# A change to a kernel

A Trainium2 kernel in Tile for eight cores. Each change is traced through the code before it is run; then its result is given, and at the end why.

## The inputs

From the reference program:

~~~python
kernel_name = 'mk_seq_preln_d2_jaxref_r8_4b84d8'
~~~

The reference program's inputs, by name, type and shape, before any split over the cores:

~~~text
L0_attn_in_features: bfloat16 [16, 256, 128]
L0_attn_Wq: bfloat16 [128, 128]
L0_attn_Wk: bfloat16 [128, 128]
L0_attn_Wv: bfloat16 [128, 128]
L0_attn_Wo: bfloat16 [128, 128]
L0_ffn_router_w: bfloat16 [128, 8]
L0_ffn_router_b: bfloat16 [8]
L0_ffn_w1: bfloat16 [8, 128, 512]
L0_ffn_b1: bfloat16 [8, 512]
L0_ffn_w2: bfloat16 [8, 512, 128]
L0_ffn_b2: bfloat16 [8, 128]
L1_attn_wq: bfloat16 [64, 128]
L1_attn_wk: bfloat16 [64, 128]
L1_attn_wv: bfloat16 [64, 128]
L1_attn_wo: bfloat16 [128, 64]
L1_ffn_w_gate: bfloat16 [128, 8]
L1_ffn_b_gate: bfloat16 [8]
L1_ffn_W1: bfloat16 [8, 128, 512]
L1_ffn_b1: bfloat16 [8, 512]
L1_ffn_W2: bfloat16 [8, 512, 128]
L1_ffn_b2: bfloat16 [8, 128]
~~~

## The kernel

This version passes the check below. Lines that stand in the diff are not repeated here, as marked.

~~~python
import math
from concourse import bass, mybir
from concourse.masks import make_identity
BF = mybir.dt.bfloat16
F32 = mybir.dt.float32
OP = mybir.AluOpType
AF = mybir.ActivationFunctionType
AX = mybir.AxisListType
EPS = 1e-5
def input_shard_spec():
    return {"L0_attn_in_features": (("core_a", "core_b", "hbm"), None, None)}
def kernel(tc, ins, outs):
    nc = tc.nc
    out = outs[0]
    V, S, P, T = nc.vector, nc.scalar, nc.gpsimd, nc.tensor
    with (
        tc.tile_pool(name="const", bufs=1) as cp,
        tc.tile_pool(name="work", bufs=2) as wp,
        tc.tile_pool(name="hp", bufs=8) as hp,
        tc.tile_pool(name="slow", bufs=1) as sp,
        tc.psum_pool(name="psum", bufs=1) as pp,
# ... lines 22 to 50 stand in the diff
        nc.sync.dma_start(out=xin[:, 0], in_=xsrc[:, 0])
        ldw(0)
        ldw(1)
        ldw(2)
        nc.sync.dma_start(out=xin[:, 1], in_=xsrc[:, 1])
        ldw(3)
        ident = cp.tile([128, 128], BF, name="ident")
        make_identity(nc, ident[:])
        cmask = cp.tile([128, 128], BF, name="cmask")
        P.memset(cmask[:], 3.0e38)
        P.affine_select(out=cmask[:], in_=cmask[:], compare_op=OP.is_ge, fill=0.0, base=0, pattern=[[1, 128]], channel_multiplier=-1)
        gm = cp.tile([128, 4], F32, name="gm")
        V.tensor_reduce(out=gm[:], in_=ident[:].rearrange("p (g j d) -> p j g d", g=4, j=4), axis=AX.XY, op=OP.add)
        idm = cp.tile([128, 4, 128], BF, name="idm")
        for j in range(4):
            S.activation(out=idm[:, j, :], in_=ident[:], func=AF.Copy, scale=gm[:, j:j + 1])
        epst = cp.tile([128, 1], F32, name="epst")
        P.memset(epst[:], EPS)
        names = [
            dict(rw="L0_ffn_router_w", rb="L0_ffn_router_b", w1="L0_ffn_w1", b1="L0_ffn_b1", w2="L0_ffn_w2", b2="L0_ffn_b2"),
            dict(rw="L1_ffn_w_gate", rb="L1_ffn_b_gate", w1="L1_ffn_W1", b1="L1_ffn_b1", w2="L1_ffn_W2", b2="L1_ffn_b2"),
        ]
        W1, W0b, W1p, W2, B2, RW = [], [], [], [], [], []
        lw = cp.tile([64, 3, 128], BF, name="lw")
        lwo = cp.tile([128, 64], BF, name="lwo")
        for l in range(2):
            n = names[l]
            rw = cp.tile([128, 8], BF, name=f"rw{l}")
            rw0 = cp.tile([128, 8], BF, name=f"rw0_{l}")
            b2 = cp.tile([8, 128], BF, name=f"b2_{l}")
            w1 = cp.tile([128, 8, 512], BF, name=f"w1_{l}")
            w0b = cp.tile([128, 8, 512], BF, name=f"w0b_{l}")
            w1p = cp.tile([128, 8, 512], BF, name=f"w1p_{l}")
            w2 = cp.tile([128, 8, 4, 128], BF, name=f"w2_{l}")
            P.memset(w0b[0:1].rearrange("p e h -> p (e h)").bitcast(F32), 0.0)
            P.memset(rw0[0:1], 0.0)
            for hh in range(2):
                es = slice(hh * 4, hh * 4 + 4)
                nc.sync.dma_start(out=w0b[1:128, es, :], in_=ins[n["w1"]][es, 0, :].unsqueeze(0).to_broadcast([127, 4, 512]))
                if hh == 0:
                    nc.sync.dma_start(out=rw[1:128], in_=ins[n["rw"]][1:128, :])
                    nc.sync.dma_start(out=rw0[1:128], in_=ins[n["rw"]][0:1, :].to_broadcast([127, 8]))
                    nc.sync.dma_start(out=rw[0:1], in_=ins[n["rb"]][:].unsqueeze(0))
                nc.sync.dma_start(out=w1[1:128, es, :], in_=ins[n["w1"]][es, 1:128, :].rearrange("e d h -> d e h"))
                nc.sync.dma_start(out=w1[0:1, es, :], in_=ins[n["b1"]][es, :].unsqueeze(0))
            nc.sync.dma_start(out=b2[:], in_=ins[n["b2"]][:, :])
            for hh in range(2):
                es = slice(hh * 4, hh * 4 + 4)
                nc.sync.dma_start(out=w2[:, es, :, :], in_=ins[n["w2"]][es, :, :].rearrange("e (p c) d -> p e c d", c=4))
            if l == 0:
                for i, nn in enumerate(("wq", "wk", "wv")):
                    nc.sync.dma_start(out=lw[:, i, :], in_=ins["L1_attn_" + nn][:, :])
                nc.sync.dma_start(out=lwo[:], in_=ins["L1_attn_wo"][:, :])
            W1.append(w1); W0b.append(w0b); W1p.append(w1p); W2.append(w2); B2.append(b2); RW.append((rw, rw0))
        wT = cp.tile([128, 3, 128], BF, name="wT")
        wqT = cp.tile([128, 4, 128], BF, name="wqT")
        def prep_w():
# ... lines 108 to 114 stand in the diff
                    V.tensor_copy(out=wT[:, 0:2], in_=tp[:, 0:2])
            S.copy(out=wT[:, 2], in_=tp[:, 2])
        lwoT = cp.tile([64, 128], BF, name="lwoT")
        AB = cp.tile([128, 2, 128], BF, name="AB")
        def prep_l1():
            tp2 = mbank([64, 128], BF, "lwotp")
            T.transpose(out=tp2[:], in_=lwo[:], identity=ident[:])
            V.tensor_copy(out=lwoT[:], in_=tp2[:])
            abp = mbank([128, 2, 128], F32, "abp")
            T.matmul(abp[:, 0, :], lhsT=lw[:, 0, :], rhs=lw[:, 1, :], start=True, stop=True)
            T.matmul(abp[:, 1, :], lhsT=lw[:, 2, :], rhs=lwoT[:], start=True, stop=True)
            V.tensor_copy(out=AB[:, 0, :], in_=abp[:, 0, :])
            V.tensor_scalar(out=AB[:, 1, :], in0=abp[:, 1, :], scalar1=float((3.0 / 64.0) ** 0.5), scalar2=None, op0=OP.mult)
        flb = []
        RWp = [cp.tile([128, 2, 8], BF, name=f"rhl{l}") for l in range(2)]
        def after(i, j):
            tc.add_manual_dep(i.ins, j.ins.name, mybir.DependencyInfo(mybir.DependencyClass.NoSync, mybir.DependencyReason.DATA), reason="order")
        def prep_e(l, anchor):
            for e in range(8):
                i = (V if l == 0 and e % 2 else P).tensor_tensor(out=W1p[l][:, e, :], in0=W1[l][:, e, :], in1=W0b[l][:, e, :], op=OP.subtract)
                after(i, anchor)
            rw, rw0 = RW[l]
            rf = cp.tile([128, 8], F32, name=f"rf{l}")
            hl = RWp[l]
            P.tensor_tensor(out=rf[:], in0=rw[:], in1=rw0[:], op=OP.subtract)
# ... lines 140 to 194 stand in the diff
        base = cp.tile([128, 1], F32, name="base")
# ... lines 196 to 422 stand in the diff
~~~

## The check

Each version is built for the chip and then run in the instruction-level simulator with its race detector on. The run must end, and the outputs must be finite and agree with the reference within bounds. A version can fail by a data race, a semaphore race, a deadlock, NaN or inf, wrong values, a read of memory that it has not written, or a refusal by the build. The simulator fills memory that was never written with NaN and refuses most reads of bytes that still belong to an earlier tile. Tile gives a tile its slot at its first write; tiles of one tag take their slots in the order in which the code first writes them, while other ready work may be reordered; a deadlock over slots is found when the kernel is built.

## Change 1, to the kernel above

~~~diff
--- before.py
+++ after.py
@@ -22,29 +22,28 @@
         tc.block(schedule_with_timeline_sim=True),
     ):
         cur = [0]
-        def bank(name):
-            return pp.tile([128, 512], F32, name=name, tag="sc", bufs=3)
-        bcnt = [0]
-        def bank2(name):
-            bcnt[0] += 1
-            if bcnt[0] % 5 in (1, 3):
-                return pp.tile([128, 512], F32, name=name, tag="h", bufs=2)
-            return bank(name)
+        def bank(name, shape=(128, 512), dt=F32):
+            return pp.tile(list(shape), dt, name=name, tag="b", bufs=2)
+        def opbank():
+            return pp.tile([128, 512], F32, name="op", tag="op", bufs=1)
         hcnt = [0]
-        def hbank(name, wide):
+        def hbank(wide):
             hcnt[0] += 1
-            if wide and hcnt[0] % 2:
-                return pp.tile([128, 512], F32, name=name, tag="sc", bufs=3)
-            return pp.tile([128, 512], F32, name=name, tag="h", bufs=2)
-        def ybank(name):
-            return pp.tile([128, 2, 128], F32, name=name, tag="y", bufs=1)
+            k = hcnt[0] % 5 if wide else 0
+            if k in (1, 3):
+                return bank("h")
+            if k == 4:
+                return opbank()
+            return pp.tile([128, 512], F32, name="h", tag="h", bufs=2)
+        def ybank():
+            return pp.tile([128, 128], F32, name="yp", tag="y", bufs=1)
         def mbank(shape, dt, name):
-            return pp.tile(shape, dt, name=name, tag=f"m{cur[0]}", bufs=1)
+            return pp.tile(shape, dt, name=name, tag=f"m{cur[0] % 2}", bufs=1)
         def wt(shape, dt, name, bufs=1):
             return wp.tile(shape, dt, name=name, tag=f"{name}_{cur[0]}", bufs=bufs)
         S.preload_act_table_set("natural_log_exp_and_others")
         xin = cp.tile([128, 2, 2, 128], BF, name="xin")
-        xsrc = ins["L0_attn_in_features"][:, :, :].rearrange("s (p b) d -> p s b d", b=2)
+        xsrc = ins["L0_attn_in_features"][:, :, :].rearrange("s (b p) d -> p s b d", b=2)
         wqkvo = cp.tile([128, 4, 128], BF, name="wqkvo")
         def ldw(i):
             nc.sync.dma_start(out=wqkvo[:, i, :], in_=ins["L0_attn_" + ("Wq", "Wk", "Wv", "Wo")[i]][:, :])
@@ -108,7 +107,7 @@
             qp = bank("wqp")
             T.matmul(qp[:], lhsT=wqkvo[:, 0, :], rhs=idm[:].rearrange("p j c -> p (j c)"), start=True, stop=True)
             S.copy(out=wqT[:].rearrange("p j c -> p (j c)"), in_=qp[:])
-            tp = pp.tile([128, 3, 128], BF, name="wtp", tag="sc", bufs=3)
+            tp = bank("wtp", (128, 3, 128), BF)
             for i in range(3):
                 T.transpose(out=tp[:, i, :], in_=wqkvo[:, 1 + i, :], identity=ident[:])
                 if i == 1:
@@ -140,55 +139,42 @@
             P.tensor_copy(out=hl[:, 0, :], in_=rf[:])
             P.tensor_tensor(out=hl[:, 1, :], in0=rf[:], in1=hl[:, 0, :], op=OP.subtract)
         def ln(src, name, ones):
-            st = wt([128, 2, 6], F32, name=name + "st")
-            mv = wt([128, 2, 2], F32, name=name + "mv")
-            ve = wt([128, 2], F32, name=name + "ve")
+            st = wt([128, 6], F32, name=name + "st")
+            mv = wt([128, 2], F32, name=name + "mv")
             rs = wt([128, 2], F32, name=name + "rs")
-            xh = wt([128, 2, 128], BF, name=name)
-            for b in range(2):
-                V.bn_stats(out=st[:, b, :], in_=src[:, b, :])
-                V.bn_aggr(out=mv[:, b, :], in_=st[:, b, :])
-            S.activation(out=ve[:], in_=mv[:, :, 1], func=AF.Ln, bias=epst[:, 0:1])
-            S.activation(out=rs[:], in_=ve[:], func=AF.Exp, scale=-0.5)
+            xh = wt([128, 128], BF, name=name)
+            V.bn_stats(out=st[:], in_=src)
+            V.bn_aggr(out=mv[:], in_=st[:])
+            S.activation(out=rs[:, 0:1], in_=mv[:, 1:2], func=AF.Ln, bias=epst[:, 0:1])
+            S.activation(out=rs[:, 1:2], in_=rs[:, 0:1], func=AF.Exp, scale=-0.5)
             if ones:
-                P.memset(xh[:, :, 0:1], 1.0)
+                P.memset(xh[:, 0:1], 1.0)
             lo = 1 if ones else 0
-            for b in range(2):
-                V.tensor_scalar(out=xh[:, b, lo:], in0=src[:, b, lo:], scalar1=mv[:, b, 0:1], scalar2=rs[:, b:b + 1], op0=OP.subtract, op1=OP.mult)
+            V.tensor_scalar(out=xh[:, lo:], in0=src[:, lo:], scalar1=mv[:, 0:1], scalar2=rs[:, 1:2], op0=OP.subtract, op1=OP.mult)
             return xh
-        def tr(xh, name, inter=False):
-            t = mbank([128, 2, 128], BF, name + "p")
-            for b in range(2):
-                T.transpose(out=t[:, b, :], in_=xh[:, b, :], identity=ident[:])
-            xT = wt([128, 256], BF, name=name)
-            if inter:
-                V.tensor_copy(out=xT[:].rearrange("p (t b) -> p b t", b=2), in_=t[:])
-            else:
-                V.tensor_copy(out=xT[:], in_=t[:].rearrange("p b t -> p (b t)"))
+        def tr(xh, name):
+            t = mbank([128, 128], BF, name + "p")
+            T.transpose(out=t[:], in_=xh[:], identity=ident[:])
+            xT = wt([128, 128], BF, name=name)
+            V.tensor_copy(out=xT[:], in_=t[:])
             return xT
-        def pre0(s):
-            x0 = xin[:, s]
+        def pre0(s, b):
+            x0 = xin[:, s, b, :]
             xh = ln(x0, "xh1", False)
-            xT = tr(xh, "xT1", True)
-            kv = mbank([128, 4, 128], F32, "kv")
-            T.matmul(kv[:, 0:2, :].rearrange("p b t -> p (b t)"), lhsT=wT[:, 0, :], rhs=xT[:], start=True, stop=True)
-            kT = wt([128, 256], BF, name="kT")
-            V.tensor_copy(out=kT[:], in_=kv[:, 0:2, :].rearrange("p b t -> p (b t)"))
-            qm = wt([128, 4, 256], BF, name="qm")
-            for jj in range(2):
-                qp = bank2("qp")
-                for j in range(2):
-                    T.matmul(qp[:, 256 * j:256 * j + 256], lhsT=wqT[:, 2 * jj + j, :], rhs=xT[:], start=True, stop=True)
-                dst = qm[:, 2 * jj:2 * jj + 2, :].rearrange("p j t -> p (j t)")
-                if jj == 0:
-                    S.copy(out=dst, in_=qp[:])
-                else:
-                    V.tensor_copy(out=dst, in_=qp[:])
-            for b in range(2):
-                T.matmul(kv[:, 2 + b, :], lhsT=xT[:, b * 128:(b + 1) * 128], rhs=wT[:, 1, :], start=True, stop=True)
-            va = wt([128, 2, 16, 9], BF, name="va")
-            P.memset(va[:, :, :, 8:9], 1.0)
-            anc = V.tensor_copy(out=va[:, :, :, 0:8], in_=kv[:, 2:4, :].rearrange("p b (h d) -> p b h d", d=8))
+            xT = tr(xh, "xT1")
+            kv = mbank([128, 2, 128], F32, "kv")
+            T.matmul(kv[:, 0, :], lhsT=wT[:, 0, :], rhs=xT[:], start=True, stop=True)
+            kT = wt([128, 128], BF, name="kT")
+            V.tensor_copy(out=kT[:], in_=kv[:, 0, :])
+            qp = bank("qp")
+            for j in range(4):
+                T.matmul(qp[:, 128 * j:128 * j + 128], lhsT=wqT[:, j, :], rhs=xT[:], start=True, stop=True)
+            qm = wt([128, 4, 128], BF, name="qm")
+            S.copy(out=qm[:].rearrange("p j t -> p (j t)"), in_=qp[:])
+            T.matmul(kv[:, 1, :], lhsT=xT[:], rhs=wT[:, 1, :], start=True, stop=True)
+            va = wt([128, 16, 9], BF, name="va")
+            P.memset(va[:, :, 8:9], 1.0)
+            anc = V.tensor_copy(out=va[:, :, 0:8], in_=kv[:, 1, :].rearrange("p (h d) -> p h d", d=8))
             return x0, kT, qm, va, anc
         ones = cp.tile([128, 1], BF, name="ones")
         P.memset(ones[:], 1.0)
@@ -196,227 +182,241 @@
         P.memset(base[:], float(math.exp(1.0 / 8.0 ** 0.5)))
         neg1 = cp.tile([128, 1], F32, name="neg1")
         P.memset(neg1[:], -1.0)
-        def fallback(op, rc, ov, kT, qm, va, oT):
-            w = wt([128, 2, 16], BF, name="w")
-            V.tensor_tensor(out=w[:], in0=ov[:, :, :, 8], in1=rc[:], op=OP.add)
-            T.matmul(op[0:1, 320:352], lhsT=ones[:], rhs=w[:].rearrange("p b h -> p (b h)"), start=True, stop=True)
-            fl = wt([1, 32], F32, name="fl")
+        def fallback(op, rc, ov, kTs, qm, vas, oT):
+            w = wt([128, 16], BF, name="w")
+            V.tensor_tensor(out=w[:], in0=ov[:, :, 8], in1=rc[:], op=OP.add)
+            T.matmul(op[0:1, 200:216], lhsT=ones[:], rhs=w[:], start=True, stop=True)
+            fl = wt([1, 16], F32, name="fl")
             fs = wt([1, 1], F32, name="fs")
-            fi = V.tensor_scalar(out=fl[:], in0=op[0:1, 320:352], scalar1=1e20, scalar2=0.0, op0=OP.is_lt, op1=OP.add, accum_out=fs[:])
-            if cur[0] == 1:
-                flb.append(fi)
+            fi = V.tensor_scalar(out=fl[:], in0=op[0:1, 200:216], scalar1=1e20, scalar2=0.0, op0=OP.is_lt, op1=OP.add, accum_out=fs[:])
+            flb.append(fi)
             bits = P.value_load(fs[0:1, 0:1].bitcast(mybir.dt.int32))
-            with tc.If(bits != 0x42000000):
-                slow(kT, qm, va, oT)
-        def slow(kT, qm, va, oT):
+            return bits
+        def slow(kTs, qm, vas, oT):
             n = cur[0]
-            qd = nc.dram_tensor(f"qd{n}", [128, 256], BF)
-            kd = nc.dram_tensor(f"kd{n}", [128, 256], BF)
-            qs = sp.tile([128, 256], BF, name="qs", tag="qs")
+            nb = len(kTs)
+            qd = nc.dram_tensor(f"qd{n}", [128, 128], BF)
+            kd = nc.dram_tensor(f"kd{n}", [128, nb, 128], BF)
+            qs = sp.tile([128, 128], BF, name="qs", tag="qs")
             P.tensor_tensor(out=qs[:], in0=qm[:, 0, :], in1=qm[:, 1, :], op=OP.add)
             P.tensor_tensor(out=qs[:], in0=qs[:], in1=qm[:, 2, :], op=OP.add)
             P.tensor_tensor(out=qs[:], in0=qs[:], in1=qm[:, 3, :], op=OP.add)
             P.dma_start(out=qd[:, :], in_=qs[:])
-            P.dma_start(out=kd[:, :], in_=kT[:])
             kt = sp.tile([128, 2, 128], BF, name="kt", tag="kt")
-            for b in range(2):
+            for kb in range(nb):
+                P.dma_start(out=kd[:, kb, :], in_=kTs[kb][:])
                 for c in range(0, 128, 32):
-                    P.dma_start(out=kt[:, b, c:c + 32], in_=kd[c:c + 32, b * 128:(b + 1) * 128].rearrange("c k -> k c"))
+                    P.dma_start(out=kt[:, kb, c:c + 32], in_=kd[c:c + 32, kb, :].rearrange("c k -> k c"))
             for hg in range(2):
-                qb = sp.tile([128, 64, 256], BF, name="qb", tag="qb")
-                P.dma_start(out=qb[:], in_=qd[hg * 64:hg * 64 + 64, :].unsqueeze(0).to_broadcast([128, 64, 256]))
-                sc = sp.tile([128, 2, 8, 256], F32, name="sc", tag="ssc")
-                tmp = sp.tile([128, 8, 256], F32, name="tmp", tag="tmp")
-                m2 = sp.tile([2, 8, 256], F32, name="m2", tag="m2")
+                qb = sp.tile([128, 64, 128], BF, name="qb", tag="qb")
+                P.dma_start(out=qb[:], in_=qd[hg * 64:hg * 64 + 64, :].unsqueeze(0).to_broadcast([128, 64, 128]))
+                sc = sp.tile([128, 2, 8, 128], F32, name="sc", tag="ssc")
+                tmp = sp.tile([128, 8, 128], F32, name="tmp", tag="tmp")
+                m2 = sp.tile([2, 8, 128], F32, name="m2", tag="m2")
                 big = qb[:].rearrange("p a q -> p (a q)").bitcast(F32).rearrange("p (i h q) -> p i h q", i=4, h=8)
                 mx = big[0:1, 0:2]
                 tm2 = big[:, 2]
-                for kb in range(2):
+                for kb in range(nb):
                     for d in range(8):
-                        kv = kt[:, kb, hg * 64 + d:hg * 64 + 64:8].unsqueeze(2).to_broadcast([128, 8, 256])
+                        kv = kt[:, kb, hg * 64 + d:hg * 64 + 64:8].unsqueeze(2).to_broadcast([128, 8, 128])
                         P.tensor_tensor(out=(sc[:, kb] if d == 0 else tmp[:]), in0=qb[:, d::8, :], in1=kv, op=OP.mult)
                         if d:
                             P.tensor_tensor(out=sc[:, kb], in0=sc[:, kb], in1=tmp[:], op=OP.add)
-                    P.affine_select(out=sc[:, kb], in_=sc[:, kb], compare_op=OP.is_ge, fill=-1e30, base=-128 * kb, pattern=[[0, 8], [1, 256]], channel_multiplier=-1)
+                    if kb == nb - 1:
+                        P.affine_select(out=sc[:, kb], in_=sc[:, kb], compare_op=OP.is_ge, fill=-1e30, base=0, pattern=[[0, 8], [1, 128]], channel_multiplier=-1)
                     P.tensor_reduce(out=(m2, tmp)[kb][0:1], in_=sc[:, kb], axis=AX.C, op=OP.max)
-                P.dma_start(out=m2[1:2], in_=tmp[0:1])
-                P.tensor_reduce(out=mx[:, 0], in_=m2[:], axis=AX.C, op=OP.max)
+                if nb == 2:
+                    P.dma_start(out=m2[1:2], in_=tmp[0:1])
+                P.tensor_reduce(out=mx[:, 0], in_=m2[0:nb], axis=AX.C, op=OP.max)
                 P.partition_broadcast(tmp[:].rearrange("p h q -> p (h q)"), mx[:, 0].rearrange("p h q -> p (h q)"))
-                for kb in range(2):
+                for kb in range(nb):
                     P.tensor_tensor(out=sc[:, kb], in0=sc[:, kb], in1=tmp[:], op=OP.subtract)
-                    P.tensor_tensor(out=sc[:, kb].rearrange("p h q -> p (h q)"), in0=base[:].to_broadcast([128, 2048]), in1=sc[:, kb].rearrange("p h q -> p (h q)"), op=OP.pow)
-                orow = sp.tile([1, 8, 256], BF, name="orow", tag="orow")
+                    P.tensor_tensor(out=sc[:, kb].rearrange("p h q -> p (h q)"), in0=base[:].to_broadcast([128, 1024]), in1=sc[:, kb].rearrange("p h q -> p (h q)"), op=OP.pow)
+                orow = sp.tile([1, 8, 128], BF, name="orow", tag="orow")
                 for d in (8, 0, 1, 2, 3, 4, 5, 6, 7):
-                    for kb in range(2):
-                        vv = va[:, kb, hg * 8:hg * 8 + 8, d].unsqueeze(2).to_broadcast([128, 8, 256])
+                    for kb in range(nb):
+                        vv = vas[kb][:, hg * 8:hg * 8 + 8, d].unsqueeze(2).to_broadcast([128, 8, 128])
                         P.tensor_tensor(out=(tmp[:], tm2)[kb], in0=sc[:, kb], in1=vv, op=OP.mult)
-                    P.tensor_tensor(out=tmp[:], in0=tmp[:], in1=tm2, op=OP.add)
+                    if nb == 2:
+                        P.tensor_tensor(out=tmp[:], in0=tmp[:], in1=tm2, op=OP.add)
                     P.tensor_reduce(out=mx[:, 0 if d == 8 else 1], in_=tmp[:], axis=AX.C, op=OP.add)
                     if d == 8:
-                        P.tensor_tensor(out=mx[:, 0], in0=mx[:, 0], in1=neg1[0:1, :].unsqueeze(2).to_broadcast([1, 8, 256]), op=OP.pow)
+                        P.tensor_tensor(out=mx[:, 0], in0=mx[:, 0], in1=neg1[0:1, :].unsqueeze(2).to_broadcast([1, 8, 128]), op=OP.pow)
                     else:
                         P.tensor_tensor(out=orow[:], in0=mx[:, 1], in1=mx[:, 0], op=OP.mult)
                         P.dma_start(out=oT[hg * 64 + d:hg * 64 + 64:8, :], in_=orow[:])
-        def heads0(x0, kT, qm, va, anc):
-            op = mbank([128, 512], F32, "op")
-            ov = op[:, 0:288].rearrange("p (b h d) -> p b h d", b=2, h=16)
+        def heads0(b, x0, kTs, qm, vas):
+            op = opbank()
+            ov = op[:, 0:144].rearrange("p (h d) -> p h d", h=16)
             for j in range(4):
-                pt = wt([128, 4, 384], BF, name="pt", bufs=2)
-                scs = []
-                for g in range(4):
-                    sc = bank2("sc")
-                    r = slice(32 * g, 32 * g + 32)
-                    T.matmul(sc[:, 0:256], lhsT=kT[r, 0:128], rhs=qm[r, j, :], start=True, stop=True)
-                    T.matmul(sc[:, 256:384], lhsT=kT[r, 128:256], rhs=qm[r, j, 128:256], start=True, stop=True)
-                    scs.append(sc)
-                for g in range(4):
-                    S.activation(out=pt[:, g, :], in_=scs[g][:, 0:384], func=AF.Exp, scale=float(1.0 / 8.0 ** 0.5))
-                for g in range(4):
-                    dg = pt[:, g, :].rearrange("p (t q) -> p t q", q=128)[:, 0:3:2, :]
-                    if g != 3:
+                if b == 0:
+                    sc = bank("sc")
+                    for g in range(4):
+                        r = slice(32 * g, 32 * g + 32)
+                        T.matmul(sc[:, 128 * g:128 * g + 128], lhsT=kTs[0][r, :], rhs=qm[r, j, :], start=True, stop=True)
+                    pt = wt([128, 4, 128], BF, name="pt", bufs=2)
+                    S.activation(out=pt[:].rearrange("p g q -> p (g q)"), in_=sc[:], func=AF.Exp, scale=float(1.0 / 8.0 ** 0.5))
+                    V.tensor_tensor(out=pt[:], in0=pt[:], in1=cmask[:].unsqueeze(1).to_broadcast([128, 4, 128]), op=OP.min)
+                    for g in range(4):
+                        T.matmul(ov[:, 4 * g + j, :], lhsT=pt[:, g, :], rhs=vas[0][:, 4 * g + j, :], start=True, stop=True)
+                    continue
+                for gg in range(2):
+                    sc = bank("sc")
+                    sv = sc[:].rearrange("p (g k q) -> p g k q", g=2, k=2)
+                    for gi in range(2):
+                        r = slice(64 * gg + 32 * gi, 64 * gg + 32 * gi + 32)
+                        for kb in range(2):
+                            T.matmul(sv[:, gi, kb, :], lhsT=kTs[kb][r, :], rhs=qm[r, j, :], start=True, stop=True)
+                    pt = wt([128, 2, 2, 128], BF, name="pt", bufs=3)
+                    S.activation(out=pt[:].rearrange("p g k q -> p (g k q)"), in_=sc[:], func=AF.Exp, scale=float(1.0 / 8.0 ** 0.5))
+                    dg = pt[:, :, 1, :]
+                    if gg == 0:
                         P.affine_select(out=dg, in_=dg, compare_op=OP.is_ge, fill=0.0, base=0, pattern=[[0, 2], [1, 128]], channel_multiplier=-1)
                     else:
                         V.tensor_tensor(out=dg, in0=dg, in1=cmask[:].unsqueeze(1).to_broadcast([128, 2, 128]), op=OP.min)
-                for g in range(4):
-                    h = 4 * g + j
-                    T.matmul(ov[:, 0, h, :], lhsT=pt[:, g, 0:128], rhs=va[:, 0, h, :], start=True, stop=True)
-                    T.matmul(ov[:, 1, h, :], lhsT=pt[:, g, 128:256], rhs=va[:, 0, h, :], start=True, stop=False)
-                    T.matmul(ov[:, 1, h, :], lhsT=pt[:, g, 256:384], rhs=va[:, 1, h, :], start=False, stop=True)
-            rc = wt([128, 2, 16], F32, name="rc")
-            V.reciprocal(out=rc[:], in_=ov[:, :, :, 8])
-            o = wt([128, 2, 128], BF, name="o")
-            V.tensor_tensor(out=o[:].rearrange("p b (h d) -> p b h d", d=8), in0=ov[:, :, :, 0:8], in1=rc[:].unsqueeze(3).to_broadcast([128, 2, 16, 8]), op=OP.mult)
+                    for gi in range(2):
+                        h = 4 * (2 * gg + gi) + j
+                        for kb in range(2):
+                            T.matmul(ov[:, h, :], lhsT=pt[:, gi, kb, :], rhs=vas[kb][:, h, :], start=(kb == 0), stop=(kb == 1))
+            rc = wt([128, 16], F32, name="rc")
+            V.reciprocal(out=rc[:], in_=ov[:, :, 8])
+            bits = fallback(op, rc, ov, kTs, qm, vas, None)
+            o = wt([128, 128], BF, name="o")
+            V.tensor_tensor(out=o[:].rearrange("p (h d) -> p h d", d=8), in0=ov[:, :, 0:8], in1=rc[:].unsqueeze(2).to_broadcast([128, 16, 8]), op=OP.mult)
             oT = tr(o, "oT")
-            fallback(op, rc, ov, kT, qm, va, oT)
-            wo = mbank([128, 2, 128], F32, "wop")
-            for b in range(2):
-                T.matmul(wo[:, b, :], lhsT=oT[:, b::2], rhs=wT[:, 2, :], start=True, stop=True)
-            x1 = wt([128, 2, 128], F32, name="x1")
+            with tc.If(bits != 0x41800000):
+                slow(kTs, qm, vas, oT)
+            wo = mbank([128, 128], F32, "wop")
+            T.matmul(wo[:], lhsT=oT[:], rhs=wT[:, 2, :], start=True, stop=True)
+            x1 = wt([128, 128], F32, name="x1")
             V.tensor_tensor(out=x1[:], in0=wo[:], in1=x0, op=OP.add)
             return x1
         def route(l, x):
-            xh = ln(x, f"xf{l}", True)
+            xh = ln(x[:], f"xf{l}", True)
             xT = tr(xh, f"xfT{l}")
-            lg = mbank([128, 2, 8], F32, "lg")
-            for b in range(2):
-                T.matmul(lg[:, b, :], lhsT=xT[:, b * 128:(b + 1) * 128], rhs=RWp[l][:, 0, :], start=True, stop=False)
-                T.matmul(lg[:, b, :], lhsT=xT[:, b * 128:(b + 1) * 128], rhs=RWp[l][:, 1, :], start=False, stop=True)
-            nm = wt([128, 2], F32, name="nm")
-            E = wt([128, 2, 8], F32, name="E")
-            sm = wt([128, 2], F32, name="sm")
-            gb = wt([128, 2, 8], BF, name="gb")
+            lg = mbank([128, 8], F32, "lg")
+            for i in range(2):
+                T.matmul(lg[:], lhsT=xT[:], rhs=RWp[l][:, i, :], start=(i == 0), stop=(i == 1))
+            nm = wt([128, 1], F32, name="nm")
+            E = wt([128, 8], F32, name="E")
+            sm = wt([128, 1], F32, name="sm")
+            gb = wt([128, 8], BF, name="gb")
+            m8 = wt([128, 8], F32, name="m8")
+            V.max(out=m8[:], in_=lg[:])
             if l == 0:
-                V.tensor_reduce(out=nm[:], in_=lg[:], axis=AX.X, op=OP.max, negate=True)
-                for b in range(2):
-                    S.activation(out=E[:, b, :], in_=lg[:, b, :], func=AF.Exp, bias=nm[:, b:b + 1])
-                m8 = wt([128, 2, 8], F32, name="m8")
-                kp = wt([128, 2, 8], F32, name="kp")
-                for b in range(2):
-                    V.max(out=m8[:, b, :], in_=lg[:, b, :])
-                V.tensor_tensor(out=kp[:], in0=lg[:], in1=m8[:, :, 1:2].to_broadcast([128, 2, 8]), op=OP.is_ge)
-                V.tensor_tensor(out=gb[:], in0=E[:], in1=kp[:], op=OP.mult)
+                V.tensor_scalar(out=nm[:], in0=m8[:, 0:1], scalar1=-1.0, scalar2=None, op0=OP.mult)
+                S.activation(out=E[:], in_=lg[:], func=AF.Exp, bias=nm[:])
+                V.scalar_tensor_tensor(out=gb[:], in0=lg[:], scalar=m8[:, 1:2], in1=E[:], op0=OP.is_ge, op1=OP.mult)
             else:
-                mx = wt([128, 2], F32, name="mx1")
-                V.tensor_reduce(out=mx[:], in_=lg[:], axis=AX.X, op=OP.max)
-                V.tensor_tensor(out=gb[:], in0=lg[:], in1=mx[:].unsqueeze(2).to_broadcast([128, 2, 8]), op=OP.is_ge)
+                V.tensor_scalar(out=gb[:], in0=lg[:], scalar1=m8[:, 0:1], scalar2=None, op0=OP.is_ge)
+                V.tensor_scalar(out=nm[:], in0=m8[:, 0:1], scalar1=-1.0, scalar2=None, op0=OP.mult)
+                S.activation(out=E[:], in_=lg[:], func=AF.Exp, bias=nm[:], accum_out=sm[:])
             xg = []
-            for ep in range(4):
-                gp = mbank([128, 2, 2, 128], F32, "gB")
-                xe = wt([128, 2, 256], BF, name="xg", bufs=4)
-                for ei in range(2):
-                    for b in range(2):
-                        T.matmul(gp[:, ei, b, :], lhsT=gb[:, b, 2 * ep + ei:2 * ep + ei + 1].to_broadcast([128, 128]), rhs=ident[:], start=True, stop=True)
-                    if ep == 0:
-                        V.tensor_tensor(out=xe[:, ei, :], in0=gp[:, ei].rearrange("p b t -> p (b t)"), in1=xT[:], op=OP.mult)
-                if ep:
-                    V.tensor_tensor(out=xe[:], in0=gp[:].rearrange("p e b t -> p e (b t)"), in1=xT[:].unsqueeze(1).to_broadcast([128, 2, 256]), op=OP.mult)
+            for ep in range(2):
+                gp = mbank([128, 4, 128], F32, "gB")
+                xe = wt([128, 4, 128], BF, name="xg", bufs=2)
+                for ei in range(4):
+                    T.matmul(gp[:, ei, :], lhsT=gb[:, 4 * ep + ei:4 * ep + ei + 1].to_broadcast([128, 128]), rhs=ident[:], start=True, stop=True)
+                for lo, hi in (((0, 1), (1, 4)) if ep == 0 else ((0, 4),)):
+                    V.tensor_tensor(out=xe[:, lo:hi], in0=gp[:, lo:hi], in1=xT[:].unsqueeze(1).to_broadcast([128, hi - lo, 128]), op=OP.mult)
                 xg.append(xe)
             if l == 0:
                 V.tensor_reduce(out=sm[:], in_=gb[:], axis=AX.X, op=OP.add)
-            else:
-                V.tensor_scalar(out=nm[:], in0=mx[:], scalar1=-1.0, scalar2=None, op0=OP.mult)
-                for b in range(2):
-                    S.activation(out=E[:, b, :], in_=lg[:, b, :], func=AF.Exp, bias=nm[:, b:b + 1], accum_out=sm[:, b:b + 1])
             V.reciprocal(out=sm[:], in_=sm[:])
-            gtp = mbank([8, 2, 128], BF, "gtp")
-            for b in range(2):
-                T.transpose(out=gtp[:, b, :], in_=gb[:, b, :], identity=ident[:])
-            gT = wt([8, 2, 128], BF, name="gT")
+            gtp = mbank([8, 128], BF, "gtp")
+            T.transpose(out=gtp[:], in_=gb[:], identity=ident[:])
+            gT = wt([8, 128], BF, name="gT")
             S.copy(out=gT[:], in_=gtp[:])
             return x, xg, gT, sm
-        def ffn(l, x, xg, gT, sm, obf=None):
-            yp = ybank("yp")
+        def ffn(l, x, xg, gT, sm, obf=None, wide=True):
+            yp = ybank()
             for e in range(8):
-                hts = []
-                for cp_ in range(2):
-                    hb = bank2("h")
-                    for ci in range(2):
-                        c = 2 * cp_ + ci
-                        T.matmul(hb[:, ci * 256:(ci + 1) * 256], lhsT=W1p[l][:, e, c::4], rhs=xg[e // 2][:, e % 2, :], start=True, stop=True)
-                    ht = hp.tile([128, 2, 256], BF, name="ht", tag="ht")
-                    if (e * 2 + cp_) % 4 != 1:
-                        S.activation(out=ht[:].rearrange("p c t -> p (c t)"), in_=hb[:], func=AF.Relu)
-                    else:
-                        V.tensor_scalar(out=ht[:].rearrange("p c t -> p (c t)"), in0=hb[:], scalar1=0.0, scalar2=None, op0=OP.max)
-                    hts.append(ht)
+                hb = hbank(wide)
+                for c in range(4):
+                    T.matmul(hb[:, c * 128:(c + 1) * 128], lhsT=W1p[l][:, e, c::4], rhs=xg[e // 4][:, e % 4, :], start=True, stop=True)
+                ht = hp.tile([128, 4, 128], BF, name="ht", tag="ht")
+                if e % 4 != 1:
+                    S.activation(out=ht[:].rearrange("p c t -> p (c t)"), in_=hb[:], func=AF.Relu)
+                else:
+                    V.tensor_scalar(out=ht[:].rearrange("p c t -> p (c t)"), in0=hb[:], scalar1=0.0, scalar2=None, op0=OP.max)
                 if e == 4:
-                    for b in range(2):
-                        T.matmul(yp[:, b, :], lhsT=gT[:, b, :], rhs=B2[l][:], start=False, stop=False)
+                    T.matmul(yp[:], lhsT=gT[:], rhs=B2[l][:], start=False, stop=False)
                 for c in range(4):
-                    for b in range(2):
-                        T.matmul(yp[:, b, :], lhsT=hts[c // 2][:, c % 2, b * 128:(b + 1) * 128], rhs=W2[l][:, e, c, :], start=(e == 0 and c == 0 and b == 0), stop=(e == 7 and c == 3 and b == 1))
-            xo = wt([128, 2, 128], F32, name="xo") if obf is None else obf
-            for b in range(2):
-                V.scalar_tensor_tensor(out=xo[:, b, :], in0=yp[:, b, :], scalar=sm[:, b:b + 1], in1=x[:, b, :], op0=OP.mult, op1=OP.add)
+                    T.matmul(yp[:], lhsT=ht[:, c, :], rhs=W2[l][:, e, c, :], start=(e == 0 and c == 0), stop=(e == 7 and c == 3))
+            xo = wt([128, 128], F32, name="xo") if obf is None else obf
+            V.scalar_tensor_tensor(out=xo[:], in0=yp[:], scalar=sm[:], in1=x[:], op0=OP.mult, op1=OP.add)
             return xo
-        def attn1(x):
-            xh = ln(x, "xh3", False)
+        def at_pre(x):
+            xh = ln(x[:], "xh3", False)
             xT = tr(xh, "xT3")
+            up = mbank([128, 128], F32, "up")
+            T.matmul(up[:], lhsT=AB[:, 0, :], rhs=xT[:], start=True, stop=True)
+            uT = wt([128, 128], BF, name="uT")
+            S.copy(out=uT[:], in_=up[:])
+            return xh, uT
+        def at_g(xhs):
             gp = mbank([128, 128], F32, "gp")
             for b in range(2):
-                T.matmul(gp[:], lhsT=xh[:, b, :], rhs=xh[:, b, :], start=(b == 0), stop=(b == 1))
+                T.matmul(gp[:], lhsT=xhs[b][:], rhs=xhs[b][:], start=(b == 0), stop=(b == 1))
             G = wt([128, 128], BF, name="G")
             V.tensor_copy(out=G[:], in_=gp[:])
-            up = bank2("up")
-            T.matmul(up[:, 0:256], lhsT=AB[:, 0, :], rhs=xT[:], start=True, stop=True)
-            uT = wt([128, 256], BF, name="uT")
-            S.copy(out=uT[:], in_=up[:, 0:256])
             t1p = mbank([128, 128], F32, "t1p")
             T.matmul(t1p[:], lhsT=G[:], rhs=AB[:, 1, :], start=True, stop=True)
             t1 = wt([128, 128], BF, name="t1")
             V.tensor_copy(out=t1[:], in_=t1p[:])
-            ap_ = mbank([128, 2, 128], F32, "atp")
-            for b in range(2):
-                T.matmul(ap_[:, b, :], lhsT=uT[:, b * 128:(b + 1) * 128], rhs=t1[:], start=True, stop=True)
-            x3 = wt([128, 2, 128], F32, name="x3")
+            return t1
+        def at_post(x, uT, t1):
+            ap_ = mbank([128, 128], F32, "atp")
+            T.matmul(ap_[:], lhsT=uT[:], rhs=t1[:], start=True, stop=True)
+            x3 = wt([128, 128], F32, name="x3")
             V.tensor_tensor(out=x3[:], in0=ap_[:], in1=x[:], op=OP.add)
             return x3
-        mine = cp.tile([128, 2, 256], BF, name="mine")
-        every = [cp.tile([128, 8, 256], BF, name=f"every{i}") for i in range(2)]
-        oview = out[:, :, :].rearrange("(r s) (p b) d -> s p r (b d)", s=2, b=2)
+        def attn1(s, xs):
+            pr = [on(2 * s + b, at_pre, xs[b]) for b in range(2)]
+            t1 = on(2 * s + 1, at_g, [p_[0] for p_ in pr])
+            return [on(2 * s + b, at_post, xs[b], pr[b][1], t1) for b in range(2)]
+        mine = cp.tile([128, 4, 128], BF, name="mine")
+        every = [cp.tile([128, 8, 128], BF, name=f"every{i}") for i in range(4)]
+        oview = out[:, :, :].rearrange("(r s) (b p) d -> s b p r d", s=2, b=2)
         def on(k, f, *a_, **kw):
             cur[0] = k
             return f(*a_, **kw)
         prep_w()
-        pa = on(0, pre0, 0)
-        xa = on(0, heads0, *pa)
-        prep_e(0, pa[-1])
-        pb = on(1, pre0, 1)
-        ra = on(0, route, 0, xa)
-        xb = on(1, heads0, *pb)
-        rb_ = on(1, route, 0, xb)
-        fa = on(0, ffn, 0, *ra)
-        prep_e(1, flb[0])
+        p, x1, r0 = {}, {}, {}
+        def heads(i):
+            s_, b = divmod(i, 2)
+            kTs = [p[2 * s_ + k][1] for k in range(b + 1)]
+            vas = [p[2 * s_ + k][3] for k in range(b + 1)]
+            x1[i] = on(i, heads0, b, p[i][0], kTs, p[i][2], vas)
+        def pre(i):
+            p[i] = on(i, pre0, *divmod(i, 2))
+        pre(0)
+        heads(0)
+        prep_e(0, p[0][-1])
+        pre(1)
+        r0[0] = on(0, route, 0, x1[0])
+        heads(1)
+        pre(2)
+        r0[1] = on(1, route, 0, x1[1])
+        heads(2)
+        pre(3)
+        r0[2] = on(2, route, 0, x1[2])
+        x2 = {0: on(0, ffn, 0, *r0[0], wide=False)}
+        heads(3)
+        r0[3] = on(3, route, 0, x1[3])
+        x2[1] = on(1, ffn, 0, *r0[1], wide=False)
+        prep_e(1, flb[3])
         on(0, prep_l1)
-        za = on(0, attn1, fa)
-        r1a = on(0, route, 1, za)
-        fb = on(1, ffn, 0, *rb_)
-        zb = on(1, attn1, fb)
-        r1b = on(1, route, 1, zb)
-        with tc.collective(replica_groups=[list(range(8))], shared_outs=[every[0][:], every[1][:]], sems=2) as cc:
-            for s, r in ((0, r1a), (1, r1b)):
-                on(s, ffn, 1, *r, obf=mine[:, s, :].rearrange("p (b d) -> p b d", b=2))
-                cc.remote_dma_broadcast_einops(every[s][:], mine[:, s, :], remote_sem=cc.sems[s], repeat="R p f -> S p R f")
-                cc.wait_inc(cc.sems[s], 16, acquire=[every[s][:]])
-                for q in range(2):
-                    (nc.sync, nc.scalar)[q].dma_start(out=oview[s][:, 4 * q:4 * q + 4], in_=every[s][:, 4 * q:4 * q + 4, :])
+        x3 = dict(enumerate(attn1(0, [x2[0], x2[1]])))
+        r1 = {i: on(i, route, 1, x3[i]) for i in (0, 1)}
+        for i in (2, 3):
+            x2[i] = on(i, ffn, 0, *r0[i])
+        x3b = attn1(1, [x2[2], x2[3]])
+        for i in (2, 3):
+            r1[i] = on(i, route, 1, x3b[i - 2])
+        with tc.collective(replica_groups=[list(range(8))], shared_outs=[e[:] for e in every], sems=4) as cc:
+            for i in range(4):
+                on(i, ffn, 1, *r1[i], obf=mine[:, i, :])
+                cc.remote_dma_broadcast_einops(every[i][:], mine[:, i, :], remote_sem=cc.sems[i], repeat="R p f -> S p R f")
+                cc.wait_inc(cc.sems[i], 16, acquire=[every[i][:]])
+                (nc.sync, nc.scalar)[i % 2].dma_start(out=oview[i // 2, i % 2], in_=every[i][:])
~~~

### Trace

1. The hunks, in order.
   - Bank helpers: tag "sc" (3) becomes "b" (2). New tag "op" (1); "h" (2), "y" (1) and m0/m1 remain.
   - `xsrc` now splits tokens as `(b p)`.
   - `wtp` moves to tag b.
   - `ln`, `tr` and `pre0` work on one 128-token block. `cur` runs 0..3, with tags `{name}_{cur}`.
   - `fallback` returns `bits` and is called before `o`. `slow` takes lists and 128 queries.
   - `heads0`: several heads' scores share one bank, and `ov` shrinks to [128,16,9].
   - `route`, `ffn` and `attn1` are split per block.
   - The driver order changes. The collective has four buffers and four semaphores, and `oview` is new.

2. PSUM space. The tags hold b 2, op 1, h 2, y 1, m0 1, m1 1, which is 8 banks of 2 KiB. The widest tile is [128,512] F32, 2048 bytes. `hbank(wide)` with k = 1, 2, 3, 4, 0 uses b, h, b, op, h. All eight banks are used and none is exceeded.

3. Do the one-slot tags m0/m1 deadlock?
   - In `pre0`, `xT1p` is copied before `kv` is first written. Between the two halves of `kv` only `qp` (tag b) is allocated.
   - In `route`, `lg` is read by `max`, by the gate and by the exp before the first `gB` write.
   - In `attn1`, `at_pre` ends on m0 and m1 before `gp`, and `gp` is copied before `t1p`.
   - `op` is written, then read by `rc`, `w`, `fl` and `o`; no second `opbank()` falls inside that span. `yp` is consumed by `xo` before the next `ybank()`.
   - No tile's last reader needs a later tile of its own tag.

4. SBUF lifetimes. `heads(1)` reads `p[0][1]` and `p[0][3]`, with tags kT_0 and va_0. `pre(2)` writes kT_2 and va_2, so the earlier ones stay. `x1`, `sm`, `gT` and the two `xg` tiles of index i are last read in `ffn(0, i)`, before `route(1, i)` or a later writer of the tag. `every` keeps its size: 4·8·128·2 = 8192 bytes against 2·8·256·2 = 8192. The `qb` scratch halves. Space closes.

5. Token layout. `xin[p, s, b]` is now token 128b + p. `heads0` with b = 1 uses key blocks 0 and 1 and masks only block 1 (`dg = pt[:, :, 1, :]`); with b = 0 it masks the only block. `oT[:]` is in block order, so `x1` row p matches `x0` row p. `oview` maps `(b p)` back, and `every[i]` is [128,8,128] against `oview[i // 2, i % 2]`, also [p, r, d]. The values agree.

6. The flag. `fl` has 16 entries. Their sum is 16.0, whose pattern is 0x41800000, as the `If` tests. The matmul into `op[0:1, 200:216]` has `start=True` and now precedes the read of `ov` by `o`. Does it destroy `ov`? The Trainium skill (PSUM) states that such a matmul clears written-bits over the bank, not data. `ov` ends at column 144 and is complete, so it survives.

7. The slow path. For nb = 1 only `kt[:,0]`, `sc[:,0]` and `m2[0:1]` are written and read; `tm2` is used under nb = 2. `qb` has 8192 BF elements, 4096 F32, equal to 4·8·128. `base` broadcasts to 1024. Its reads are all covered.

8. Accumulation pairs in `ov` for b = 1: kb = 0 has start true, kb = 1 start false, and both target the same head. Could the next head's start fall between them, since block 0 needs no mask? Successive TensorE accesses of one bank keep queue order in code order, so each pair stays adjacent. This closes.

9. New operands. `scalar_tensor_tensor` in `route` takes `lg` from PSUM and `m8`, `E` from SBUF: one PSUM tensor. `V.max` reads 8 values. `tensor_tensor` for `w` has one PSUM input. All are legal.

10. The score matmuls. The old code took a fresh bank per g: `sc = bank2("sc")` inside `for g in range(4)`, with both matmuls into it using the same rows r. The new code at b = 0 has `sc = bank("sc")` outside the g loop, then `T.matmul(sc[:, 128 * g:128 * g + 128], lhsT=kTs[0][r, :], rhs=qm[r, j, :], ...)`.
    - Trip j = 0: g = 0 uses rows 0-31 and columns 0-127; g = 1 rows 32-63 and columns 128-255; g = 2 rows 64-95 and 256-383; g = 3 rows 96-127 and 384-511. The four row tiles write one 2 KiB bank over all four quadrants.
    - For b = 1, gg = 0: gi = 0 writes columns 0-255 from rows 0-31, gi = 1 columns 256-511 from rows 32-63, same bank. gg = 1 repeats this with rows 64-95 and 96-127. The last trip j = 3 is the same.

11. Is there an order between those writes? All are on TensorE, with disjoint columns and no wait or other engine between them. The Trainium skill's tensor-engine page says matmuls in distinct row groups run concurrently, starting about 4 ns apart. Its PSUM page says two TensorE writes from different row tiles of one tiling mode into one bank and quadrant raise the collision error at 4 or more columns; here there are 128. Tile gives two TensorE instructions queue order only, which does not suffice across row tiles; the Tile page's advice is to give each row tile its own PSUM tile. The removed per-g banks supplied exactly that.

12. Other same-bank cases. `yp` mixes K = 8 and K = 128 matmuls, not two row tiles at different positions. `lg`, `gB`, `kv` and `qp` use all 128 rows. The conflict is confined to `sc`.

13. The collective. `cc.sems[i]` has its own wait of 16 and its own buffer for i = 0..3, and `mine[:, i]` is disjoint per i. No two broadcasts share a semaphore. `flb[3]` exists when `prep_e(1, ...)` runs, since four `heads` calls precede it.

14. Weighing. Layout, slots, flag and collective all close. The remaining fault is the shared score bank, met on the first `heads(0)` trip on every schedule. The forecast is an unordered PSUM bank conflict between row tiles. The doubt is whether the detector models concurrent row tiles; if it does not, the values come out right and the version would pass.

Verdict before the run: it fails with a data race (chance of passing: 42 in 100).

### Result

The version failed with a data race.

~~~text
concourse.bass_interp.WorkerRaceCondition: Worker process crashed during simulation: 1 (exit code 1), 2 (exit code 1), 3 (exit code 1), 4 (exit code 1), 5 (exit code 1), 6 (exit code 1), 7 (exit code 1), 8 (exit code 1)
Worker 1 raised bass_rust.PsumBankConflict: PSUM bank conflict (core 0): PE WRITE(sc_239) and the earlier PE WRITE(sc_239) both use PSUM bank 1, partitions 0-31, and nothing orders them: the earlier instruction is PE instruction #28 and engine PE is only synchronized with PE instructions through #22. PSUM collision: two Tensor Engine matmuls from different row tiles (stationary operands at SBUF partitions 0 and 32, tiling mode 32x128) write the same PSUM bank quadrant (partitions 0-127 and 0-127) without ordering. The PE array runs different row tiles of one tiling mode concurrently; on trn2 t [cut]
Prior Instruction I-240 :  PE Matmult wait:S[Activation_88]>=15 out=[dt.float32@sc_239_set:[[512, 128], [1, 128]]] in=[dt.bfloat16@qm_232_set:[[512, 32], [1, 128]], dt.bfloat16@kT_225_set:[[128, 32], [1, 128]]] start_tensor_calc=True stop_tensor_calc=True tile_size=(32, 128) tile_position=(0, 0) ldweights=False  layer=timed_kernel
Current Instruction I-241 :  PE Matmult out=[dt.float32@sc_239_set+128:[[512, 128], [1, 128]]] in=[dt.bfloat16@qm_232_set+16384:[[512, 32], [1, 128]], dt.bfloat16@kT_225_set+4096:[[128, 32], [1, 128]]] start_tensor_calc=True stop_tensor_calc=True tile_size=(32, 128) tile_position=(32, 0) ldweights=False  layer=timed_kernel
Prior Instruction Traceback:
File "kernel.py", line 394, in kernel
heads(0)
File "kernel.py", line 390, in heads
x1[i] = on(i, heads0, b, p[i][0], kTs, p[i][2], vas)
File "kernel.py", line 383, in on
return f(*a_, **kw)
File "kernel.py", line 256, in heads0
E
~~~

## Trying a fix

Steps 10 and 11 found it: I-240 at tile_position (0, 0) and I-241 at (32, 0) both write sc_239 in bank 1. A repair can keep one row tile per score bank; gathering four j under one g supplies it without another bank, and b = 1 takes the same.

~~~diff
--- before.py
+++ after.py
@@ -249,15 +249,15 @@
             op = opbank()
             ov = op[:, 0:144].rearrange("p (h d) -> p h d", h=16)
-            for j in range(4):
+            for g in range(4):
+                r = slice(32 * g, 32 * g + 32)
                 if b == 0:
                     sc = bank("sc")
-                    for g in range(4):
-                        r = slice(32 * g, 32 * g + 32)
-                        T.matmul(sc[:, 128 * g:128 * g + 128], lhsT=kTs[0][r, :], rhs=qm[r, j, :], start=True, stop=True)
+                    for j in range(4):
+                        T.matmul(sc[:, 128 * j:128 * j + 128], lhsT=kTs[0][r, :], rhs=qm[r, j, :], start=True, stop=True)
                     pt = wt([128, 4, 128], BF, name="pt", bufs=2)
                     S.activation(out=pt[:].rearrange("p g q -> p (g q)"), in_=sc[:], func=AF.Exp, scale=float(1.0 / 8.0 ** 0.5))
                     V.tensor_tensor(out=pt[:], in0=pt[:], in1=cmask[:].unsqueeze(1).to_broadcast([128, 4, 128]), op=OP.min)
-                    for g in range(4):
-                        T.matmul(ov[:, 4 * g + j, :], lhsT=pt[:, g, :], rhs=vas[0][:, 4 * g + j, :], start=True, stop=True)
+                    for j in range(4):
+                        T.matmul(ov[:, 4 * g + j, :], lhsT=pt[:, j, :], rhs=vas[0][:, 4 * g + j, :], start=True, stop=True)
                     continue
                 for gg in range(2):
@@ -265,7 +265,6 @@
                     sv = sc[:].rearrange("p (g k q) -> p g k q", g=2, k=2)
                     for gi in range(2):
-                        r = slice(64 * gg + 32 * gi, 64 * gg + 32 * gi + 32)
                         for kb in range(2):
-                            T.matmul(sv[:, gi, kb, :], lhsT=kTs[kb][r, :], rhs=qm[r, j, :], start=True, stop=True)
+                            T.matmul(sv[:, gi, kb, :], lhsT=kTs[kb][r, :], rhs=qm[r, 2 * gg + gi, :], start=True, stop=True)
                     pt = wt([128, 2, 2, 128], BF, name="pt", bufs=3)
                     S.activation(out=pt[:].rearrange("p g k q -> p (g k q)"), in_=sc[:], func=AF.Exp, scale=float(1.0 / 8.0 ** 0.5))
@@ -276,5 +275,5 @@
                         V.tensor_tensor(out=dg, in0=dg, in1=cmask[:].unsqueeze(1).to_broadcast([128, 2, 128]), op=OP.min)
                     for gi in range(2):
-                        h = 4 * (2 * gg + gi) + j
+                        h = 4 * g + 2 * gg + gi
                         for kb in range(2):
                             T.matmul(ov[:, h, :], lhsT=pt[:, gi, kb, :], rhs=vas[kb][:, h, :], start=(kb == 0), stop=(kb == 1))
~~~

Each score tile now receives matmuls from one row tile only, and a slot of tag b passes to another row tile after the exp has read it. Head 4g + j keeps its rows, query slice and value columns; PSUM stays at 8 banks, and the tile sizes are unchanged. The risk is a second fault that the first hid, in the later heads, the slow path or the four-part collective, none of which the failing run reached. Chance of passing: 82 in 100.

The patched version passed the check.

The run confirms that with one row tile per score bank the version passes, later heads and the four-part collective included; it was not run on a chip. The patch cures the fault. It keeps the shared banks and gives up only the overlap of row tiles within one bank. Neither the `b == 0` nor the `b == 1` hunks were run alone, and the result does not show whether the arm with `slow` was taken.

## Why change 1 failed

The rule that decides the case is on the Trainium skill's PSUM page: matmuls of different row tiles in one tiling mode may not write one bank and quadrant at once, and software has to keep them apart. Disjoint columns do not. Before the change, each g called `bank2("sc")`, and both its matmuls used one r. A chip would be harmed: the page reports error 1004 at 4 or more fp32 columns per matmul.

The trace in hindsight. The forecast was right. Steps 10 and 11 decided it, and they hold. The message settles the doubt in step 14 whether the detector models concurrent row tiles.

Step 3 argued from the code order of the first writes, which the check's slot rule fixes for tiles of one tag; the patched version keeps those tags and built.

To carry over. When a change packs several matmuls into one PSUM bank, check the start partitions of their stationary operands: matmuls of one tiling mode whose operands start at different row positions are different row tiles, and neither disjoint columns nor TensorE queue order protects a bank quadrant that both write.
